# A change to a kernel

A Trainium2 kernel in raw Bass. Each change is traced through the code before it is run; then its result is given, and at the end why.

## The inputs

From the reference program:

~~~python
kernel_name = 'mk_gnn_resnorm_d2_gnn_r32_d7d7f8'
~~~

The reference program's inputs, by name, type and shape:

~~~text
x: float32 [3125, 256]
src: int32 [50000]
dst: int32 [50000]
L0_gnn_W0: float32 [256, 512]
L0_gnn_b0: float32 [256]
L0_gnn_W1: float32 [256, 512]
L0_gnn_b1: float32 [256]
L1_gnn_W_self: float32 [256, 256]
L1_gnn_W_neigh: float32 [256, 256]
~~~

## The kernel

This version passes the check below. Parts that the changes do not touch are left out, as marked.

~~~python
from contextlib import ExitStack
import concourse.bass as bass
from concourse import mybir
N, E, F = 3125, 50000, 256
# ... lines 5 to 17 stand in the diff
MAXK = 32
EPS = 1e-5
NEG = -3.0e38
ROUND = 12582912.0
TG = [7, 6, 6, 6]
TG0 = [0, 7, 13, 19]
F32, F16, I32 = mybir.dt.float32, mybir.dt.float16, mybir.dt.int32
ALU = mybir.AluOpType
ACT = mybir.ActivationFunctionType
X = mybir.AxisListType.X
ds = bass.ds
def gnn(nc, x, src, dst, w0, b0, w1, b1, wself, wneigh, out):
    ctx = ExitStack()
    with ctx:
        sem_names = set()
        def sem(name):
            assert name not in sem_names
            sem_names.add(name)
            return ctx.enter_context(nc.semaphore(name))
        class Arena:
            def __init__(self, at, end):
                self.at, self.end = at, end
            def __call__(self, name, shape, dt):
                size = 2 if dt == F16 else 4
# ... lines 42 to 45 left out
                assert self.at <= self.end, (name, self.at, self.end)
                return t
        keep = Arena((nc.sbuf_base + 31) // 32 * 32, nc.sbuf_usable_end)
        ct_at = keep.at
        ct = keep("ct", [P, NT, N], F16)
# ... lines 51 to 74 stand in the diff
        edges_i = pre("edges_i", [EG, 2, EQ, P], I32)
        edges_f = pre("edges_f", [EG, 2, EQ, P], F32)
# ... lines 77 to 84 stand in the diff
        wcol = pre("wcol", [P, 1], F32)
        cover = pre("cover", [P, CH], F32)
        cover2 = pre("cover2", [P, CH], F32)
# ... lines 88 to 94 stand in the diff
        bcol = pre("bcol", [128, 2], F32)
        junk = pre("junk", [128, 2 * F], F32)
        stat = pre("stat", [128, 8], F32)
        stat_r = pre("stat_r", [8, 2], F32)
        sv = pre("sv", [1, 2, 8], F32)
        sw = pre("sw", [1, 16], F32)
        svi = pre("svi", [1, 8], I32)
        sbits = pre("sbits", [1, 8], I32)
        srow = pre("srow", [1, 6], F32)
# ... lines 104 to 109 left out
        xy = [lay(f"xy{i}", [P, BT, F], F32) for i in range(2)]
        tr_sb = [lay(f"tr_sb{i}", [128, 2, P], F32) for i in range(2)]
        t2 = [lay(f"t2_{i}", [P, F], F32) for i in range(2)]
        hb = [lay(f"hb{i}", [P, F], F32) for i in range(2)]
        part = [lay(f"part{i}", [P, 2 * F], F16) for i in range(2)]
        work = lay("work", [P, F], F32)
        m8 = lay("m8", [P, 8], F32)
# ... lines 117 to 122 stand in the diff
        wt_dram = nc.dram_tensor("wt_dram", (2, 128, 4 * F), F32).ap()
        h1_dram = nc.dram_tensor("h1_dram", (NT, P, F), F32).ap()
        parts_dram = [nc.dram_tensor(f"parts_dram{i}", (NT, P, 2 * F), F16).ap() for i in range(2)]
        z_dram = nc.dram_tensor("z_dram", (NT, P, F), F32).ap()
# ... lines 127 to 137 stand in the diff
        edge_keys, win_lims, lims_rows = sem("edge_keys"), sem("win_lims"), sem("lims_rows")
        keys_t, lims_b, rows_t = sem("keys_t"), sem("lims_b"), sem("rows_t")
        diag_ready = sem("diag_ready")
        wt_psum, wt_copied, wt_stored = sem("wt_psum"), sem("wt_copied"), sem("wt_stored")
# ... lines 142 to 147 stand in the diff
        x_split, x_parts, stats3 = sem("x_split"), sem("x_parts"), sem("stats3")
        deg_done, rdeg_ready = sem("deg_done"), sem("rdeg_ready")
        agg_done, agg_copied = sem("agg_done"), sem("agg_copied")
        tp_done, tp_copied = sem("tp_done"), sem("tp_copied")
        mm_done, bank_read = sem("mm_done"), sem("bank_read")
        relu_ready, lo_ready = sem("relu_ready"), sem("lo_ready")
        part_stored = [sem("part_stored0"), sem("part_stored1")]
        self_loaded, xy_loaded = sem("self_loaded"), [sem("xy_loaded0"), sem("xy_loaded1")]
        wts_loaded, wsn_loaded = [sem("wts_loaded0"), sem("wts_loaded1")], sem("wsn_loaded")
        var_ready, sd_ready, y_ready = sem("var_ready"), sem("sd_ready"), sem("y_ready")
        hn_copied, sparse_ready, sphi_ready, sp_lo = sem("hn_copied"), sem("sparse_ready"), sem("sphi_ready"), sem("sp_lo")
        sp_stored, z_stored = [sem("sp_stored0"), sem("sp_stored1")], sem("z_stored")
        z_ready = sem("z_ready")
        xs_loaded = [[sem(f"xs_loaded{l}_{c}") for c in range(NB)] for l in (2, 3)]
        c_loaded = [sem("c_loaded0"), sem("c_loaded1")]
        n3_done, n3_read = sem("n3_done"), sem("n3_read")
        z_loaded, o_stored = [sem(f"z_loaded{i}") for i in range(BT)], [sem(f"o_stored{i}") for i in range(BT)]
        o_ready, var3, sd3 = sem("o_ready"), sem("var3"), sem("sd3")
        dve_step, act_step, pool_step = sem("dve_step"), sem("act_step"), sem("pool_step")
# ... lines 167 to 170 left out
        phase_of = {p: NB + i for i, p in enumerate(phases2)}
# ... lines 172 to 179 left out
        def _(sp):
            sp.dma_start(edges_i[:, 0], src.rearrange("(g q p) -> q g p", g=EQ, p=P)).then_inc(src_loaded, 16)
            sp.dma_start(edges_i[:, 1], dst.rearrange("(g q p) -> q g p", g=EQ, p=P)).then_inc(dst_loaded, 16)
# ... lines 183 to 186 left out
                         allow_slow_non_contiguous=True).then_inc(b_loaded, 16)
            sp.dma_start(xs32[:, :, :], x.rearrange("(t p) f -> p t f", p=P)).then_inc(x_loaded, 16)
            sp.wait_ge(wt_copied, 4)
            sp.dma_start(wt_dram.rearrange("l p f -> p l f"), w_t[:, :, :, :].rearrange("p l c f -> p l (c f)")
                         ).then_inc(wt_stored, 16)
# ... lines 192 to 198 stand in the diff
                store_slab(t + 1, 1)
            store_slab(NT - 1, 0)
            sp.wait_ge(tr_done, 4 * NT)
            sp.wait_ge(x_split, NT)
            sp.wait_ge(slab_stored[0], 16 * 13)
            sp.wait_ge(slab_stored[1], 16 * 12)
            sp.dma_start(wt_sb[:, :, :].rearrange("p c f -> p (c f)"), wt_dram[0]).then_inc(wts_loaded[0], 16)
            sp.dma_start(bias_sb[:, :], b0.rearrange("(o f) -> o f", o=1).broadcast_to([P, F])).then_inc(wts_loaded[0], 16)
            sp.dma_start(wsn_sb[:, :, 0:F], wself.rearrange("(c p) f -> p c f", p=128)).then_inc(wsn_loaded, 16)
            sp.dma_start(wsn_sb[:, :, F:2 * F], wneigh.rearrange("(c p) f -> p c f", p=128)).then_inc(wsn_loaded, 16)
            def load_self(dram, n):
                sp.dma_start(selfb[:, :, :], dram[ds(n * BT, BT), :, :].rearrange("t p f -> p t f")
                             ).then_inc(self_loaded, 16)
            load_self(x_t, 0)
            def store_h(n, phase):
                for i in range(BT):
                    b = i % 2
                    sp.wait_ge(lo_ready, 5 * phase + i + 1)
                    T = n * BT + i
                    sp.dma_start(parts_dram[0][ds(T, 1), :, :].rearrange("o p n -> (o p) n"), part[b][:, :]
# ... lines 219 to 234 left out
            sp.dma_start(xy[0][:, :, :], x_t[0:BT, :, :].rearrange("t p f -> p t f")).then_inc(xy_loaded[0], 16)
            sp.dma_start(xy[1][:, :, :], x_t[BT:2 * BT, :, :].rearrange("t p f -> p t f")).then_inc(xy_loaded[1], 16)
# ... lines 237 to 245 left out
            sp.dma_start(bias_sb[:, :], b1.rearrange("(o f) -> o f", o=1).broadcast_to([P, F])).then_inc(wts_loaded[1], 16)
            for kind, n in phases2:
# ... lines 248 to 253 left out
                for i in range(BT):
                    b, T = i % 2, n * BT + i
                    sp.wait_ge(z_ready, T + 1)
                    sp.dma_start(z_dram[T], xy[n % 2][:, i, :]).then_inc(z_stored, 16)
# ... lines 258 to 280 left out
            with sp.Fori(0, NB - 1) as g:
# ... lines 282 to 290 left out
        def _(pool):
            nc.gpsimd.iota(iota16[:, :], [[1, KEY]], base=0, channel_multiplier=0,
                           allow_small_or_imprecise_dtypes=True).then_inc(const_ready, 1)
            nc.gpsimd.iota(woff[:, :], [[KEY, NW]], base=0, channel_multiplier=0,
                           allow_small_or_imprecise_dtypes=True).then_inc(const_ready, 1)
            nc.gpsimd.iota(inc_f[:, :], [[1, CH]], base=1, channel_multiplier=0,
                           allow_small_or_imprecise_dtypes=True).then_inc(const_ready, 1)
            nc.gpsimd.iota(rev_f[:, :], [[-1, CH]], base=CH, channel_multiplier=0,
                           allow_small_or_imprecise_dtypes=True).then_inc(const_ready, 1)
            nc.gpsimd.iota(wcol[:, :], [[0, 1]], base=0, channel_multiplier=1,
# ... lines 301 to 320 stand in the diff
                                        scales[0:P, 0:1].broadcast_to([P, F]), ALU.mult).then_inc(pool_step, 1)
                pool.wait_ge(pool_step, step + 2)
                nc.gpsimd.tensor_tensor(xparts[:, F:2 * F], xscaled[:, :], xparts[:, 0:F], ALU.subtract
                                        ).then_inc(pool_step, 1)
                pool.wait_ge(pool_step, step + 3)
                pool.sem_inc(x_parts, 1)
                nc.gpsimd.tensor_copy(xs[:, ds(t, 1), :].rearrange("p o f -> p (o f)"), xparts[:, :]
# ... lines 328 to 334 stand in the diff
            def step(ins):
                done[0] += 1
                ins.then_inc(dve_step, 1)
                dve.wait_ge(dve_step, done[0])
            v = nc.vector
            for j, (s, size) in enumerate(((src_loaded, P), (dst_loaded, W))):
                dve.wait_ge(s, 16)
                step(v.tensor_copy(edges_f[:, j], edges_i[:, j]))
                step(v.tensor_scalar(hi_f[:, j], edges_f[:, j], 1.0 / size, 0.5 / size - 0.5, ALU.mult, ALU.add))
                step(v.tensor_scalar(hi_f[:, j], hi_f[:, j], ROUND, -ROUND, ALU.add, ALU.add))
            v.scalar_tensor_tensor(srcp[:, :, :], hi_f[:, 0], -float(P), edges_f[:, 0], ALU.mult, ALU.add
                                   ).then_inc(edge_keys, 1)
# ... lines 347 to 352 stand in the diff
            for j in range(2):
                for g in range(EQ):
                    last = v.tensor_scalar(wdiag[:, j, g, :], identf[0:EG, 0:EG], wlim[:, j, g:g + 1], None, ALU.mult)
            last.then_inc(diag_ready, 1)
            dve.wait_ge(keys_t, 1)
            v.tensor_copy(srcp_t[:, 0:CH], bank[0][0:P, 0:CH]).then_inc(dve_step, 1)
            done[0] += 1
            step(v.tensor_copy(key_t[:, 0:CH], bank[1][0:P, 0:CH]))
            dve.wait_ge(lims_b, 1)
            step(v.tensor_scalar(cover[:, :], bank[2][0:P, 0:CH], wcol[:, :], None, ALU.is_le))
            step(v.scalar_tensor_tensor(cover2[:, :], bank[3][0:P, 0:CH], wcol[:, :], cover[:, :], ALU.is_ge, ALU.mult))
            step(v.tensor_tensor(cover3[:, :], cover2[:, :], rev_f[:, :], ALU.mult))
            step(v.tensor_tensor(cover4[:, :], cover2[:, :], inc_f[:, :], ALU.mult))
# ... lines 366 to 371 stand in the diff
            v.tensor_scalar(lim[:, 6:7], lim[:, 5:6], 1.0, None, ALU.max).then_inc(win_lims, 1)
            dve.wait_ge(rows_t, 1)
            step(v.memset(rows[:, :, :], 0.0))
# ... lines 375 to 382 stand in the diff
            dve.wait_ge(b_loaded, 16)
            v.tensor_reduce(stat[:, 3:5], bcol[:, :].rearrange("p (h o) -> p h o", o=1), X, ALU.max,
                            apply_absolute_value=True).then_inc(stat_ready, 1)
            dve.wait_ge(wn_loaded, 16)
            v.tensor_reduce(stat[:, 5:7], wn_nat[:, :, :], X, ALU.max, apply_absolute_value=True
                            ).then_inc(stat_ready, 1)
            dve.wait_ge(stat_psum, 1)
            step(v.tensor_reduce(stat_r[:, 0:1], bank[5][0:8, 0:128], X, ALU.max))
            v.tensor_reduce(stat_r[:, 1:2], bank[5][0:8, 0:128], X, ALU.add).then_inc(stat_red, 1)
            dve.wait_ge(stat_row, 1)
            step(v.tensor_copy(sv[:, :, :], bank[6][0:1, 0:16].rearrange("p (a b) -> p a b", a=2)))
# ... lines 394 to 396 left out
            step(v.tensor_tensor(sw[:, 2:3], sw[:, 4:5], sw[:, 0:1], ALU.mult))
            step(v.tensor_tensor(sw[:, 5:6], sw[:, 2:3], sw[:, 1:2], ALU.add))
            step(v.tensor_tensor(sw[:, 3:4], sv[:, 1, 5:6], sv[:, 1, 6:7], ALU.add))
            step(v.tensor_scalar(sw[:, 6:7], sw[:, 3:4], 1.01 * F ** 0.5, None, ALU.mult))
            step(v.tensor_scalar(sw[:, 8:11], sw[:, 4:7], 1e-20, None, ALU.max))
            step(v.tensor_scalar(svi[:, 0:3], sw[:, 8:11].bitcast(I32), 0x7F800000, None, ALU.bitwise_and))
            step(v.tensor_scalar(sbits[:, 0:3], svi[:, 0:3], -1.0, float(268 << 23), ALU.mult, ALU.add))
            step(v.tensor_copy(srow[:, 0:3], sbits[:, 0:3].bitcast(F32)))
            v.tensor_scalar(srow[:, 3:6], svi[:, 0:3].bitcast(F32), 2.0 ** -14, None, ALU.mult).then_inc(scale_row, 1)
# ... lines 406 to 412 stand in the diff
                off = woff[:, ds(w, 1)]
                with dve.Fori(g0, g1) as j:
                    chunk = nc.s_assert_within((j - g0) * G + first, 0, CH,
# ... lines 416 to 422 stand in the diff
            dve.wait_ge(tr_free, 4 * NT + 2)
            step(v.tensor_reduce(rdeg_dst[:, :], deg_part[:, :, :], X, ALU.add))
# ... lines 425 to 432 stand in the diff
                dve.wait_ge(mm_done, Q + 1)
                v.scalar_tensor_tensor(t1[:, :], ps[0:P, 0:F], 1.0, bias_sb[:, :], ALU.mult, ALU.add
                                       ).then_inc(dve_step, 1)
                dve.wait_ge(dve_step, base + 1)
                v.scalar_tensor_tensor(t2[i % 2][:, :], ps[0:P, F:2 * F], rdeg_src[:, ds(T, 1)], t1[:, :],
                                       ALU.mult, ALU.add).then_inc(bank_read, 1)
                dve.wait_ge(bank_read, Q + 1)
            def low_part1(Q, i):
                dve.wait_ge(relu_ready, Q + 1)
                v.scalar_tensor_tensor(part[i % 2][:, F:2 * F], hb[i % 2][:, :], scales[0:P, 1:2],
                                       part[i % 2][:, 0:F], ALU.mult, ALU.subtract).then_inc(lo_ready, 1)
            dve.wait_ge(wts_loaded[0], 32)
            base0 = done[0]
            with dve.Fori(0, NB) as n:
# ... lines 447 to 452 left out
            done[0] = base0 + NT
# ... lines 454 to 475 left out
            def low_part2(n, i):
                T, b = n * BT + i, i % 2
                dve.wait_ge(sphi_ready, T + 1)
                v.scalar_tensor_tensor(part[b][:, F:2 * F], sparse[b][:, :], scales[0:P, 2:3], part[b][:, 0:F],
                                       ALU.mult, ALU.subtract).then_inc(sp_lo, 1)
            def phase_c(n):
                Q0 = BT * phase_of["C", n]
                for i in range(BT):
# ... lines 484 to 488 left out
                    dve.sem_inc(bank_read, 1)
# ... lines 490 to 502 left out
            dve.sem_inc(n3_read, BT)
            with dve.Fori(0, NB) as g:
                for i in range(BT):
                    T = g * BT + i
                    base = base3 + T * 4
# ... lines 508 to 510 left out
                    v.scalar_tensor_tensor(zt, ps[0:P, 0:F], rdeg_dst[:, ds(T, 1)], zt, ALU.mult, ALU.add
                                           ).then_inc(dve_step, 1)
                    dve.wait_ge(dve_step, base + 1)
                    v.scalar_tensor_tensor(zt, ps[0:P, F:2 * F], rdeg_dst[:, ds(T, 1)], zt, ALU.mult, ALU.add
                                           ).then_inc(dve_step, 1)
                    dve.wait_ge(dve_step, base + 2)
                    v.bn_stats(st6[i % 2][:, :], zt).then_inc(dve_step, 1)
                    dve.wait_ge(dve_step, base + 3)
                    dve.sem_inc(stats3, 1)
                    v.bn_aggr(mv[i % 2][:, :], st6[i % 2][:, :]).then_inc(var3, 1)
                    dve.wait_ge(sd3, T + 1)
                    v.reciprocal(sd[i % 2][:, 1:2], sd[i % 2][:, 0:1]).then_inc(dve_step, 1)
                    dve.wait_ge(dve_step, base + 4)
                    dve.wait_ge(o_stored[i], g * 16)
                    v.tensor_scalar(xy[1][:, i, :], zt, mv[i % 2][:, 0:1], sd[i % 2][:, 1:2],
                                    ALU.subtract, ALU.mult).then_inc(o_ready, 1)
                    dve.wait_ge(o_ready, T + 1)
                    dve.sem_inc(n3_read, 1)
        @block.scalar
        def _(act):
            a = nc.scalar
            act.wait_ge(w_loaded, 32)
            act.wait_ge(const_ready, NCONST)
# ... lines 534 to 537 left out
            act.sem_inc(act_sums, 1)
            for l in range(2):
                for h in range(2):
                    act.wait_ge(wt_psum, 2 * l + h + 1)
                    b = bank[6 + h]
                    a.activation(w_t[:, l, :, h * 128:(h + 1) * 128],
                                 b[:, :].rearrange("p (c o) -> p c o", c=4), ACT.Copy).then_inc(wt_copied, 1)
            act.sem_inc(win_free, 2)
            act.sem_inc(tr_free, 2)
# ... lines 547 to 561 stand in the diff
            def tr_copy(t):
                for g in range(4):
                    act.wait_ge(tr_done, 4 * t + g + 1)
                    a.activation(ct[:, ds(t, 1), TG0[g] * P:(TG0[g] + TG[g]) * P].rearrange("p o (b s) -> p (o b) s", s=P),
# ... lines 566 to 580 stand in the diff
            act.wait_ge(slab_stored[1], 16 * 12)
            act.wait_ge(x_split, NT)
            def agg_copy(k, n, par, l):
                act.wait_ge(agg_done, k + 1)
                for f in range(2):
                    for h, (lo, wd) in enumerate(((0, H0), (H0, H1))):
                        last = a.activation(nt_sb[par][:, f, lo:lo + wd], agg[f][h][:, 0:wd], ACT.Copy,
                                            scale=scales[:, 3 + l:4 + l])
                last.then_inc(agg_copied, 1)
# ... lines 590 to 660 left out
            with act.Fori(0, NB) as g:
# ... lines 662 to 665 left out
        def _(pe):
            mm = nc.tensor.matmul
            pe.wait_ge(const_ready, NCONST)
            for j, (m, b) in enumerate(((srcp, bank[0]), (key, bank[1]))):
                pe.wait_ge(edge_keys, j + 1)
                for g in range(EQ):
                    last = nc.tensor.transpose(b[0:P, g * EG:(g + 1) * EG], m[:, g, :], identf[0:EG, 0:EG])
            last.then_inc(keys_t, 1)
# ... lines 674 to 680 stand in the diff
            for l in range(2):
                for h in range(2):
                    if l:
                        pe.wait_ge(wt_copied, h + 1)
                    for c in range(4):
# ... lines 686 to 694 stand in the diff
            pe.wait_ge(stat_red, 1)
            pe.wait_ge(wt_copied, 4)
            mm(bank[6][0:1, 0:8], stat_r[:, 0:1], identf[0:8, 0:8], start=True, stop=True)
            mm(bank[6][0:1, 8:16], stat_r[:, 1:2], identf[0:8, 0:8], start=True, stop=True).then_inc(stat_row, 1)
            pe.wait_ge(scale_row, 1)
# ... lines 700 to 710 stand in the diff
                g0 = pe.value_load(table[0:1, 1, ds(w, 1)], min_val=0, max_val=NW * CH)
                g1 = pe.value_load(table[0:1, 1, ds(w + 1, 1)], min_val=0, max_val=NW * CH)
                pe.wait_ge(win_free, w + 1)
                for k in range(G):
                    pe.wait_ge(hot_ready, g0 * G + k + 1)
                    job(q, k, k == 0, False)
                with pe.If(g0 + 1 < g1):
                    with pe.Fori(g0 + 1, g1) as j:
                        for k in range(G):
                            pe.wait_ge(hot_ready, j * G + k + 1)
                            job(q, k, False, False)
            def transposes(t, par):
                pe.wait_ge(win_free, WT * t + WT + 2)
# ... lines 724 to 747 stand in the diff
                def one(t, start, stop):
                    for h, (lo, wd) in enumerate(((0, H0), (H0, H1))):
                        for f in range(2):
                            for p in range(2):
                                if isinstance(t, int):
                                    lhs = xs[:, t, p * F + f * 128:p * F + f * 128 + 128]
                                    rhs = ct[:, t, ds(n * BT * P + lo, wd)]
                                else:
                                    lhs = xs[:, ds(t, 1), p * F + f * 128:p * F + f * 128 + 128].rearrange("p o f -> p (o f)")
                                    rhs = ct[:, ds(t, 1), ds(n * BT * P + lo, wd)].rearrange("p o f -> p (o f)")
                                last = mm(agg[f][h][:, 0:wd], lhs, rhs, start=start and p == 0, stop=stop and p == 1,
                                          skip_group_check=True)
                    return last
                if parts is None:
                    one(0, True, False)
                    with pe.Fori(1, NT - 1) as t:
# ... lines 764 to 772 left out
            def transpose_tile(Q, tile):
                pe.wait_ge(tp_copied, Q)
                for c in range(2):
                    last = nc.tensor.transpose(tp[:, c, :], tile[:, c * 128:(c + 1) * 128], identf[0:P, 0:P])
                last.then_inc(tp_done, 1)
            def products(n, Q0, nt, selfs):
                pe.wait_ge(self_loaded, selfs * 16)
                transpose_tile(Q0, selfb[:, 0, :])
                for i in range(BT):
# ... lines 782 to 786 left out
                    for c in range(2):
                        mm(ps[0:P, 0:F], tr_sb[i % 2][:, c, :], wt_sb[:, c, :], start=c == 0, stop=c == 1,
                           skip_group_check=True)
                    for c in range(2):
                        last = mm(ps[0:P, F:2 * F], nt[:, c, i * P:(i + 1) * P], wt_sb[:, 2 + c, :],
# ... lines 792 to 797 stand in the diff
                aggregate(n, n)
                products(n - 1, (n - 1) * BT, nt_sb[0], n)
                aggregate(n + 1, n + 1)
                products(n, n * BT, nt_sb[1], n + 1)
            pe.wait_ge(agg_copied, NB)
# ... lines 803 to 805 left out
            def sparse_products(n):
                Q0 = BT * phase_of["C", n]
                pe.wait_ge(y_ready, n * BT + 1)
                transpose_tile(Q0, xy[n % 2][:, 0, :])
                for i in range(BT):
                    if i + 1 < BT:
                        pe.wait_ge(y_ready, n * BT + i + 2)
                        transpose_tile(Q0 + i + 1, xy[n % 2][:, i + 1, :])
                    pe.wait_ge(tp_copied, Q0 + i + 1)
                    pe.wait_ge(bank_read, free_at(Q0 + i, i))
                    for c in range(2):
                        last = mm(dense[i % 2][0:P, :], tr_sb[i % 2][:, c, :], wsn_sb[:, c, :], start=c == 0, stop=c == 1)
                    last.then_inc(mm_done, 1)
# ... lines 819 to 834 left out
            for g0, g1, s, cnt in ((0, 3, c_loaded[0], 48), (3, NB, c_loaded[1], 32)):
                pe.wait_ge(s, cnt)
                with pe.Fori(g0, g1) as g:
                    for i in range(BT):
                        T = g * BT + i
                        pe.wait_ge(n3_read, T + 1)
                        for b in range(NT):
                            last = mm(bank[i][0:P, :], ct[:, ds(T, 1), b * P:(b + 1) * P].rearrange("p o d -> p (o d)"),
                                      xs[:, b, :], start=b == 0, stop=b == NT - 1)
                        last.then_inc(n3_done, 1)
# ... lines 845 to 860 left out
~~~

## The check

Each version is built for the chip and then run in the instruction-level simulator with its race detector on. The run must end, and the outputs must be finite and agree with the reference within bounds. A version can fail by a data race, a semaphore race, a deadlock, NaN or inf, wrong values, a read of memory that it has not written, or a refusal by the build. The simulator fills memory that was never written with NaN and refuses most reads of bytes that still belong to an earlier tile.

## Change 1, to the kernel above

~~~diff
--- before.py
+++ after.py
@@ -5,13 +5,18 @@
 P = 125
 NT = N // P
 CH = E // P
+SLAB = N + 3
 G = 4
 W = 25
 WT = P // W
 NW = N // W
+S = 5
+SH = 63
 KEY = NT * W
 B0W = 13
 EQ, EG = 4, CH // 4
+DQ = 4
+DR = (NT + DQ - 1) // DQ
 BT = 5
 NB = NT // BT
 H0, H1 = 313, 312
@@ -51,24 +56,29 @@
         xs = keep("xs", [P, NT, 2 * F], F16)
         identf = keep("identf", [128, 128], F32)
         ident16 = keep("ident16", [P, P], F16)
-        ones16 = keep("ones16", [P, 1], F16)
+        sel8 = keep("sel8", [P, DR, 8], F16)
         onesf = keep("onesf", [1, 128], F32)
         scales = keep("scales", [128, 6], F32)
-        rdeg_src = keep("rdeg_src", [P, NT], F32)
+        rdeg_src = keep("rdeg_src", [P, DR * DQ], F32)
         rdeg_dst = keep("rdeg_dst", [P, NT], F32)
         deg_part = keep("deg_part", [P, NT, 4], F32)
         epsb = keep("epsb", [P, 1], F32)
         xs32 = xs[:, :, :].bitcast(F32)
         shared_at = keep.at
         bld = Arena(shared_at, nc.sbuf_usable_end)
-        slab = [bld(f"slab{i}", [P, NT, P], F16) for i in range(2)]
-        key_hot = [bld(f"key_hot{k}", [P, KEY], F16) for k in range(G)]
-        src_hot = [bld(f"src_hot{k}", [P, P], F16) for k in range(G)]
+        slab = [bld(f"slab{i}", [P, SLAB], F16) for i in range(2)]
+        slab3 = [t[:, 0:N].rearrange("p (b d) -> p b d", d=P) for t in slab]
+        src_hot2 = [bld(f"src_hot{i}", [P, S, 128], F16) for i in range(2)]
+        key_hot2 = [bld(f"key_hot{i}", [P, S, KEY], F16) for i in range(2)]
+        src_hot = [src_hot2[0][:, k, :] for k in range(G)]
+        key_hot = [key_hot2[0][:, k, :] for k in range(G)]
+        job_key = bld("job_key", [P, NW, S], F32)
+        job_src = bld("job_src", [P, NW, S], F32)
         iota16 = bld("iota16", [P, KEY], F16)
         key_t = bld("key_t", [P, CH + G], F32)
         srcp_t = bld("srcp_t", [P, CH + G], F32)
         woff = bld("woff", [P, NW], F32)
-        table = bld("table", [1, 2, 128], I32)
+        table = bld("table", [1, 3, 128], I32)
         xscaled = bld("xscaled", [P, F], F32)
         xparts = bld("xparts", [P, 2 * F], F16)
         pre = Arena(ct_at, ct_at + NT * N * 2)
@@ -77,8 +87,17 @@
         hi_f = pre("hi_f", [EG, 2, EQ, P], F32)
         srcp = pre("srcp", [EG, EQ, P], F32)
         key = pre("key", [EG, EQ, P], F32)
+        jcol = pre("jcol", [EG, EQ, P], F32)
         wlim = pre("wlim", [EG, 2, EQ], F32)
-        onesq = pre("onesq", [EG, P], F32)
+        onesq = pre("onesq", [P, P], F32)
+        gather_k = [pre(f"gather_k{i}", [EG, EQ, P], F16) for i in range(3)]
+        chunk_no = pre("chunk_no", [EG, EQ], F32)
+        slot_no = pre("slot_no", [EG, NW, S], F32)
+        fdiag = pre("fdiag", [P, NW], F32)
+        firsts = pre("firsts", [EG, NW], F32)
+        want = pre("want", [EG, NW, S], F32)
+        pick = pre("pick", [EG, EQ, NW, S], F16)
+        jwin = pre("jwin", [P, NW, S], F32)
         wdiag = pre("wdiag", [EG, 2, EQ, EG], F32)
         inc_f = pre("inc_f", [P, CH], F32)
         rev_f = pre("rev_f", [P, CH], F32)
@@ -88,7 +107,7 @@
         cover3 = pre("cover3", [P, CH], F32)
         cover4 = pre("cover4", [P, CH], F32)
         lim = pre("lim", [P, 8], F32)
-        rows = pre("rows", [1, 4, 128], F32)
+        rows = pre("rows", [1, 5, 128], F32)
         w_nat = pre("w_nat", [128, 2, 2, 2 * F], F32)
         w_t = pre("w_t", [128, 2, 4, F], F32)
         wn_nat = pre("wn_nat", [128, 2, F], F32)
@@ -117,6 +136,7 @@
         st6 = [lay(f"st6_{i}", [P, 6], F32) for i in range(2)]
         mv = [lay(f"mv{i}", [P, 2], F32) for i in range(2)]
         sd = [lay(f"sd{i}", [P, 2], F32) for i in range(2)]
+        deg_rows = xy[1][0:8, 0:2, :].rearrange("p i f -> p (i f)")[:, 0:DQ * P]
         t1 = work
         sparse = t2
         c_dram = nc.dram_tensor("c_dram", (NT, P, N), F16).ap()
@@ -127,11 +147,11 @@
         x_t = x.rearrange("(t p) f -> t p f", p=P)
         out_t = out.rearrange("(t p) f -> t p f", p=P)
         bank = [ctx.enter_context(nc.psum_tensor(f"bank{i}", [128, 512], F32)) for i in range(8)]
+        pick_bank = [[bank[0], bank[1]], [bank[2], bank[3]], [bank[4], bank[5]]]
         tr16 = [bank[4 + i][:, :].bitcast(F16).rearrange("p (k c) -> p k c", c=128) for i in range(2)]
         agg = [[bank[0], bank[1]], [bank[2], bank[3]]]
         tp = bank[4][:, 0:2 * P].rearrange("p (c n) -> p c n", c=2)
         dense = [bank[5], bank[6]]
-        degb = bank[7]
         const_ready = sem("const_ready")
         src_loaded, dst_loaded = sem("src_loaded"), sem("dst_loaded")
         x_loaded, w_loaded, wn_loaded, b_loaded = sem("x_loaded"), sem("w_loaded"), sem("wn_loaded"), sem("b_loaded")
@@ -142,6 +162,9 @@
         stat_ready, stat_psum, stat_red, stat_row = sem("stat_ready"), sem("stat_psum"), sem("stat_red"), sem("stat_row")
         scale_row, scale_psum, scale_ready = sem("scale_row"), sem("scale_psum"), sem("scale_ready")
         table_ready, act_sums = sem("table_ready"), sem("act_sums")
+        first_rows, picked, job_table = sem("first_rows"), sem("picked"), sem("job_table")
+        firsts_b, fdiag_ready = sem("firsts_b"), sem("fdiag_ready")
+        win_hot, win_done, deg_summed, deg_copied = sem("win_hot"), sem("win_done"), sem("deg_summed"), sem("deg_copied")
         hot_ready, jobs_done = sem("hot_ready"), sem("jobs_done")
         win_free, tr_done, tr_free = sem("win_free"), sem("tr_done"), sem("tr_free")
         slab_stored = [sem("slab_stored0"), sem("slab_stored1")]
@@ -192,7 +215,7 @@
             def store_slab(t, par):
                 sp.wait_ge(win_free, WT * t + WT + 2)
                 sp.dma_start(c_dram[ds(t, 1), :, :].rearrange("o p n -> (o p) n"),
-                             slab[par][:, :, :].rearrange("p b d -> p (b d)")).then_inc(slab_stored[par], 16)
+                             slab[par][:, 0:N]).then_inc(slab_stored[par], 16)
             with sp.Fori(0, NT // 2) as m:
                 t = m * 2
                 store_slab(t, 0)
@@ -301,20 +324,28 @@
                            allow_small_or_imprecise_dtypes=True).then_inc(const_ready, 1)
             nc.gpsimd.memset(identf[:, :], 0.0).then_inc(pool_step, 1)
             nc.gpsimd.memset(ident16[:, :], 0.0).then_inc(pool_step, 1)
-            nc.gpsimd.memset(ones16[:, :], 1.0).then_inc(const_ready, 1)
+            nc.gpsimd.memset(sel8[:, :, :], 0.0).then_inc(pool_step, 1)
+            for i in range(2):
+                nc.gpsimd.memset(slab[i][:, N:SLAB], 0.0).then_inc(const_ready, 1)
+            nc.gpsimd.iota(chunk_no[:, :], [[EG, EQ]], base=0, channel_multiplier=1,
+                           allow_small_or_imprecise_dtypes=True).then_inc(const_ready, 1)
+            nc.gpsimd.iota(slot_no[:, :, :], [[0, NW], [1, S]], base=0, channel_multiplier=0,
+                           allow_small_or_imprecise_dtypes=True).then_inc(const_ready, 1)
             nc.gpsimd.memset(onesf[:, :], 1.0).then_inc(const_ready, 1)
             nc.gpsimd.memset(onesq[:, :], 1.0).then_inc(const_ready, 1)
             nc.gpsimd.memset(epsb[:, :], EPS).then_inc(const_ready, 1)
             nc.gpsimd.memset(key_t[:, CH:CH + G], -1.0).then_inc(const_ready, 1)
             nc.gpsimd.memset(srcp_t[:, CH:CH + G], 0.0).then_inc(const_ready, 1)
             nc.gpsimd.memset(stat[:, :], 0.0).then_inc(const_ready, 1)
-            pool.wait_ge(pool_step, 2)
+            pool.wait_ge(pool_step, 3)
+            nc.gpsimd.affine_select(out=sel8[:, :, :], in_=sel8[:, :, :], compare_op=ALU.not_equal, fill=1.0, base=0,
+                                    pattern=[[1, DR], [-1, 8]], channel_multiplier=0).then_inc(const_ready, 1)
             for m, n in ((identf, 128), (ident16, P)):
                 nc.gpsimd.affine_select(out=m[:, :], in_=m[:, :], compare_op=ALU.not_equal, fill=1.0, base=0,
                                         pattern=[[-1, n]], channel_multiplier=1).then_inc(const_ready, 1)
             pool.wait_ge(scale_ready, 1)
             with pool.Fori(0, NT) as t:
-                step = 2 + 3 * t
+                step = 3 + 3 * t
                 nc.gpsimd.tensor_tensor(xscaled[:, :], xs32[:, ds(t, 1), :].rearrange("p o f -> p (o f)"),
                                         scales[0:P, 0:1].broadcast_to([P, F]), ALU.mult).then_inc(pool_step, 1)
                 nc.gpsimd.tensor_tensor(xparts[:, 0:F], xs32[:, ds(t, 1), :].rearrange("p o f -> p (o f)"),
@@ -328,7 +359,7 @@
                                       ).then_inc(x_split, 1)
                 pool.wait_ge(x_split, t + 1)
                 pool.sem_inc(x_parts, 1)
-        NCONST = 14
+        NCONST = 18
         @block.vector
         def _(dve):
             done = [0]
@@ -347,6 +378,11 @@
             step(v.scalar_tensor_tensor(key[:, :, :], hi_f[:, 1], float(KEY - W), edges_f[:, 1], ALU.mult, ALU.add))
             v.scalar_tensor_tensor(key[:, :, :], hi_f[:, 0], float(W), key[:, :, :], ALU.mult, ALU.add
                                    ).then_inc(edge_keys, 1)
+            v.tensor_copy(gather_k[0][:, :, :], hi_f[:, 1]).then_inc(edge_keys, 1)
+            step(v.scalar_tensor_tensor(jcol[:, :, :], hi_f[:, 1], -float(W), edges_f[:, 1], ALU.mult, ALU.add))
+            step(v.scalar_tensor_tensor(jcol[:, :, :], hi_f[:, 0], float(W), jcol[:, :, :], ALU.mult, ALU.add))
+            v.tensor_scalar(gather_k[1][:, :, :], jcol[:, :, :], 1.0, None, ALU.add).then_inc(edge_keys, 1)
+            v.tensor_copy(gather_k[2][:, :, :], srcp[:, :, :]).then_inc(edge_keys, 1)
             step(v.tensor_reduce(wlim[:, 0, :], hi_f[:, 1], X, ALU.min))
             step(v.tensor_reduce(wlim[:, 1, :], hi_f[:, 1], X, ALU.max))
             dve.wait_ge(const_ready, NCONST)
@@ -366,6 +402,7 @@
             step(v.tensor_reduce(lim[:, 0:1], cover3[:, :], X, ALU.max))
             step(v.tensor_reduce(lim[:, 1:2], cover4[:, :], X, ALU.max))
             step(v.tensor_scalar(lim[:, 2:3], lim[:, 0:1], -1.0, float(CH), ALU.mult, ALU.add))
+            v.tensor_scalar(fdiag[:, :], identf[0:P, 0:NW], lim[:, 2:3], None, ALU.mult).then_inc(fdiag_ready, 1)
             step(v.tensor_tensor(lim[:, 3:4], lim[:, 1:2], lim[:, 2:3], ALU.subtract))
             step(v.tensor_scalar(lim[:, 4:5], lim[:, 3:4], 1.0 / G, (G - 1.0) / G + 0.5 / G - 0.5, ALU.mult, ALU.add))
             step(v.tensor_scalar(lim[:, 5:6], lim[:, 4:5], ROUND, -ROUND, ALU.add, ALU.add))
@@ -375,8 +412,34 @@
             step(v.memset(rows[:, 3, :], 1.0))
             step(v.tensor_copy(rows[:, 0, 0:NW], bank[4][0:1, 0:NW]))
             step(v.tensor_copy(rows[:, 2, 0:NW], bank[4][0:1, 128:128 + NW]))
+            step(v.tensor_reduce(rows[:, 4, 0:1], bank[4][0:1, 256:256 + NW], X, ALU.max))
             step(v.tensor_tensor_scan(rows[:, 1, 1:NW + 1], rows[:, 3, 0:NW], rows[:, 2, 0:NW], 0.0, ALU.mult, ALU.add))
-            v.tensor_copy(table[:, :, :], rows[:, 0:2, :]).then_inc(table_ready, 1)
+            step(v.tensor_copy(table[:, 0:2, :], rows[:, 0:2, :]))
+            v.tensor_copy(table[:, 2, 0:1], rows[:, 4, 0:1]).then_inc(table_ready, 1)
+            dve.wait_ge(firsts_b, 1)
+            step(v.tensor_copy(firsts[:, :], bank[5][0:EG, 0:NW]))
+            step(v.tensor_tensor(want[:, :, :], slot_no[:, :, :],
+                                 firsts[:, :].rearrange("p (w o) -> p w o", o=1).broadcast_to([EG, NW, S]), ALU.add))
+            for g in range(EQ):
+                last = v.tensor_scalar(pick[:, g, :, :], want[:, :, :], chunk_no[:, g:g + 1], None, ALU.is_equal)
+            last.then_inc(first_rows, 1)
+            dve.wait_ge(picked, 1)
+            for h, (w0_, w1_) in enumerate(((0, SH), (SH, NW))):
+                n = (w1_ - w0_) * S
+                v.tensor_copy(jwin[:, w0_:w1_, :].rearrange("p w s -> p (w s)"), pick_bank[0][h][0:P, 0:n]
+                              ).then_inc(dve_step, 1)
+                v.tensor_copy(job_src[:, w0_:w1_, :].rearrange("p w s -> p (w s)"), pick_bank[2][h][0:P, 0:n]
+                              ).then_inc(dve_step, 1)
+                done[0] += 2
+            dve.wait_ge(dve_step, done[0])
+            for h, (w0_, w1_) in enumerate(((0, SH), (SH, NW))):
+                n = (w1_ - w0_) * S
+                step(v.scalar_tensor_tensor(job_key[:, w0_:w1_, :].rearrange("p w s -> p (w s)"),
+                                            jwin[:, w0_:w1_, :].rearrange("p w s -> p (w s)"), float(KEY),
+                                            pick_bank[1][h][0:P, 0:n], ALU.mult, ALU.add))
+            v.scalar_tensor_tensor(job_key[:, :, :], job_key[:, :, :], -1.0,
+                                   woff[:, :].rearrange("p (w o) -> p w o", o=1).broadcast_to([P, NW, S]),
+                                   ALU.add, ALU.subtract).then_inc(job_table, 1)
             dve.wait_ge(x_loaded, 16)
             v.tensor_reduce(stat[0:P, 0:1], xs32[:, :, :].rearrange("p t f -> p (t f)"), X, ALU.max,
                             apply_absolute_value=True).then_inc(stat_ready, 1)
@@ -406,7 +469,26 @@
             dve.wait_ge(scale_psum, 1)
             v.tensor_copy(scales[:, :], bank[7][:, 0:6]).then_inc(scale_ready, 1)
             dve.wait_ge(table_ready, 1)
-            with dve.Fori(0, NW) as w:
+            dve.wait_ge(job_table, 1)
+            def quick_hots(w, b):
+                dve.wait_ge(win_done, w + 1)
+                v.tensor_tensor(src_hot2[b][:, :, :],
+                                iota16[:, 0:128].rearrange("p (o a) -> p o a", o=1).broadcast_to([P, S, 128]),
+                                job_src[:, ds(w, 1), :].rearrange("p w (s o) -> p (w s) o", o=1).broadcast_to([P, S, 128]),
+                                ALU.is_equal)
+                for s in range(S):
+                    last = v.tensor_scalar(key_hot2[b][:, s, :], iota16[:, :],
+                                           job_key[:, ds(w, 1), s:s + 1].rearrange("p w s -> p (w s)"), None, ALU.is_equal)
+                last.then_inc(win_hot, 1)
+            most = dve.value_load(table[0:1, 2, 0:1], min_val=0, max_val=CH)
+            quick = dve.If(most < S + 1)
+            with quick:
+                with dve.Fori(0, NW // 4) as m:
+                    for j in range(4):
+                        quick_hots(m * 4 + j, j % 2)
+                quick_hots(NW - 1, 0)
+            slow = dve.If(most > S)
+            with slow, dve.Fori(0, NW) as w:
                 first = dve.value_load(table[0:1, 0, ds(w, 1)], min_val=0, max_val=CH)
                 g0 = dve.value_load(table[0:1, 1, ds(w, 1)], min_val=0, max_val=NW * CH)
                 g1 = dve.value_load(table[0:1, 1, ds(w + 1, 1)], min_val=0, max_val=NW * CH)
@@ -416,7 +498,7 @@
                                                skip_runtime_bounds_check_because="groups cover whole chunks up to the padding")
                     for k in range(G):
                         dve.wait_ge(jobs_done, j * G + k + 1)
-                        v.tensor_scalar(src_hot[k][:, :], iota16[:, 0:P], srcp_t[:, ds(chunk + k, 1)], None,
+                        v.tensor_scalar(src_hot[k][:, 0:P], iota16[:, 0:P], srcp_t[:, ds(chunk + k, 1)], None,
                                         ALU.is_equal)
                         v.tensor_scalar(key_hot[k][:, :], iota16[:, :], off, key_t[:, ds(chunk + k, 1)], ALU.add,
                                         ALU.is_equal).then_inc(hot_ready, 1)
@@ -425,8 +507,14 @@
             step(v.tensor_scalar(rdeg_dst[:, :], rdeg_dst[:, :], 1.0, None, ALU.max))
             step(v.reciprocal(rdeg_dst[:, :], rdeg_dst[:, :]))
             step(v.tensor_scalar(rdeg_dst[:, :], rdeg_dst[:, :], scales[0:P, 5:6], None, ALU.mult))
-            dve.wait_ge(deg_done, NT)
-            step(v.tensor_scalar(rdeg_src[:, :], degb[0:P, 0:NT], 1.0, None, ALU.max))
+            dve.wait_ge(deg_summed, 1)
+            dve.wait_ge(slab_stored[0], 16 * 13)
+            dve.wait_ge(slab_stored[1], 16 * 12)
+            dve.wait_ge(x_split, NT)
+            v.tensor_copy(deg_rows, bank[7][0:8, 0:DQ * P]).then_inc(deg_copied, 1)
+            dve.wait_ge(deg_done, 1)
+            step(v.tensor_scalar(rdeg_src[:, :].rearrange("p (j q) -> p j q", q=DQ),
+                                 bank[7][0:P, 0:DQ * 8].rearrange("p (q j) -> p j q", j=8)[:, 0:DR, :], 1.0, None, ALU.max))
             step(v.reciprocal(rdeg_src[:, :], rdeg_src[:, :]))
             def affine(T, Q, i, base):
                 ps = dense[i % 2]
@@ -547,15 +635,18 @@
             act.wait_ge(table_ready, 1)
             act.wait_ge(wt_stored, 16)
             act.wait_ge(scale_ready, 1)
-            def win_copy(t, par, u):
+            def win_copy(t, par, u, quick):
                 w = t * WT + u
-                g1 = act.value_load(table[0:1, 1, ds(w + 1, 1)], min_val=0, max_val=NW * CH)
-                act.wait_ge(jobs_done, g1 * G + G)
+                if quick:
+                    act.wait_ge(win_done, w + 3)
+                else:
+                    g1 = act.value_load(table[0:1, 1, ds(w + 1, 1)], min_val=0, max_val=NW * CH)
+                    act.wait_ge(jobs_done, g1 * G + G)
                 if u == 0:
                     act.wait_ge(slab_stored[par], t * 8 if par == 0 else (t - 1) * 8)
                 q = (par + u) % 2
-                out0 = slab[par][:, 0:B0W, u * W:(u + 1) * W]
-                out1 = slab[par][:, B0W:NT, u * W:(u + 1) * W]
+                out0 = slab3[par][:, 0:B0W, u * W:(u + 1) * W]
+                out1 = slab3[par][:, B0W:NT, u * W:(u + 1) * W]
                 a.activation(out0, bank[2 * q][0:P, 0:B0W * W].rearrange("p (b d) -> p b d", d=W), ACT.Copy)
                 a.activation(out1, bank[2 * q + 1][0:P, 0:(NT - B0W) * W].rearrange("p (b d) -> p b d", d=W),
                              ACT.Copy).then_inc(win_free, 1)
@@ -566,15 +657,21 @@
                                  tr16[g % 2][0:P, 0:TG[g], 0:P], ACT.Copy,
                                  accum_out=deg_part[:, ds(t, 1), g:g + 1].rearrange("p o g -> p (o g)")
                                  ).then_inc(tr_free, 1)
-            for u in range(WT):
-                win_copy(0, 0, u)
-            with act.Fori(0, NT // 2) as m:
-                t = m * 2 + 1
-                for par, tt in ((1, t), (0, t + 1)):
-                    win_copy(tt, par, 0)
-                    tr_copy(tt - 1)
-                    for u in range(1, WT):
-                        win_copy(tt, par, u)
+            def copies(quick):
+                for u in range(WT):
+                    win_copy(0, 0, u, quick)
+                with act.Fori(0, NT // 2) as m:
+                    t = m * 2 + 1
+                    for par, tt in ((1, t), (0, t + 1)):
+                        win_copy(tt, par, 0, quick)
+                        tr_copy(tt - 1)
+                        for u in range(1, WT):
+                            win_copy(tt, par, u, quick)
+            most = act.value_load(table[0:1, 2, 0:1], min_val=0, max_val=CH)
+            with act.If(most < S + 1):
+                copies(True)
+            with act.If(most > S):
+                copies(False)
             tr_copy(NT - 1)
             act.wait_ge(tr_done, 4 * NT)
             act.wait_ge(slab_stored[0], 16 * 13)
@@ -674,7 +771,7 @@
             pe.wait_ge(diag_ready, 1)
             for j in range(2):
                 for g in range(EQ):
-                    last = mm(bank[2 + j][0:P, g * EG:(g + 1) * EG], onesq[:, :], wdiag[:, j, g, :],
+                    last = mm(bank[2 + j][0:P, g * EG:(g + 1) * EG], onesq[0:EG, :], wdiag[:, j, g, :],
                               start=True, stop=True)
             last.then_inc(lims_b, 1)
             pe.wait_ge(w_loaded, 32)
@@ -686,9 +783,21 @@
                         last = nc.tensor.transpose(bank[6 + h][:, c * 128:(c + 1) * 128],
                                                    w_nat[:, l, h, c * 128:(c + 1) * 128], identf[:, :])
                     last.then_inc(wt_psum, 1)
+            pe.wait_ge(fdiag_ready, 1)
+            mm(bank[5][0:EG, 0:NW], onesq[:, 0:EG], fdiag[:, :], start=True, stop=True).then_inc(firsts_b, 1)
             pe.wait_ge(win_lims, 1)
             mm(bank[4][0:1, 0:P], lim[:, 2:3], identf[0:P, 0:P], start=True, stop=True)
-            mm(bank[4][0:1, 128:128 + P], lim[:, 6:7], identf[0:P, 0:P], start=True, stop=True).then_inc(rows_t, 1)
+            mm(bank[4][0:1, 128:128 + P], lim[:, 6:7], identf[0:P, 0:P], start=True, stop=True)
+            mm(bank[4][0:1, 256:256 + P], lim[:, 3:4], identf[0:P, 0:P], start=True, stop=True).then_inc(rows_t, 1)
+            pe.wait_ge(first_rows, 1)
+            pe.wait_ge(edge_keys, 5)
+            for i in range(3):
+                for h, (w0_, w1_) in enumerate(((0, SH), (SH, NW))):
+                    for g in range(EQ):
+                        last = mm(pick_bank[i][h][0:P, 0:(w1_ - w0_) * S], gather_k[i][:, g, :],
+                                  pick[:, g, w0_:w1_, :].rearrange("p w s -> p (w s)"), start=g == 0, stop=g == EQ - 1)
+            last.then_inc(picked, 1)
+            pe.wait_ge(job_table, 1)
             pe.wait_ge(stat_ready, 3)
             pe.wait_ge(act_sums, 1)
             nc.tensor.transpose(bank[5][0:8, 0:128], stat[:, :], identf[:, :]).then_inc(stat_psum, 1)
@@ -700,11 +809,23 @@
             mm(bank[7][:, 0:6], onesf[:, :], srow[:, :], start=True, stop=True).then_inc(scale_psum, 1)
             pe.wait_ge(table_ready, 1)
             pe.sem_inc(jobs_done, G)
+            pe.sem_inc(win_done, 2)
             def job(q, k, start, stop):
                 pe_kw = dict(start=start, stop=stop, skip_group_check=True)
-                mm(bank[2 * q][0:P, 0:B0W * W], src_hot[k][:, :], key_hot[k][:, 0:B0W * W], **pe_kw)
-                mm(bank[2 * q + 1][0:P, 0:(NT - B0W) * W], src_hot[k][:, :], key_hot[k][:, B0W * W:KEY], **pe_kw
+                mm(bank[2 * q][0:P, 0:B0W * W], src_hot[k][:, 0:P], key_hot[k][:, 0:B0W * W], **pe_kw)
+                mm(bank[2 * q + 1][0:P, 0:(NT - B0W) * W], src_hot[k][:, 0:P], key_hot[k][:, B0W * W:KEY], **pe_kw
                    ).then_inc(jobs_done, 1)
+            def quick_window(t, par, u):
+                w = t * WT + u
+                q = b = (par + u) % 2
+                pe.wait_ge(win_hot, w + 1)
+                pe.wait_ge(win_free, w + 1)
+                for s in range(S):
+                    kw = dict(start=s == 0, stop=s == S - 1, skip_group_check=True)
+                    mm(bank[2 * q][:, 0:B0W * W], src_hot2[b][:, s, :], key_hot2[b][:, s, 0:B0W * W], **kw)
+                    last = mm(bank[2 * q + 1][:, 0:(NT - B0W) * W], src_hot2[b][:, s, :],
+                              key_hot2[b][:, s, B0W * W:KEY], **kw)
+                last.then_inc(win_done, 1)
             def window(t, par, u):
                 w = t * WT + u
                 q = (par + u) % 2
@@ -724,24 +845,38 @@
                 for g in range(4):
                     pe.wait_ge(tr_free, 4 * t + g + 1)
                     for i in range(TG[g]):
-                        last = nc.tensor.transpose(tr16[g % 2][0:P, i, 0:P], slab[par][:, TG0[g] + i, :], ident16[:, :])
+                        last = nc.tensor.transpose(tr16[g % 2][:, i, 0:P],
+                                                   slab[par][:, (TG0[g] + i) * P:(TG0[g] + i) * P + 128], ident16[:, :])
                     last.then_inc(tr_done, 1)
-            for u in range(WT):
-                window(0, 0, u)
-            with pe.Fori(0, NT // 2) as m:
-                t = m * 2 + 1
-                for par, tt in ((1, t), (0, t + 1)):
-                    window(tt, par, 0)
-                    transposes(tt - 1, 1 - par)
-                    for u in range(1, WT):
-                        window(tt, par, u)
+            def windows(one_window):
+                for u in range(WT):
+                    one_window(0, 0, u)
+                with pe.Fori(0, NT // 2) as m:
+                    t = m * 2 + 1
+                    for par, tt in ((1, t), (0, t + 1)):
+                        one_window(tt, par, 0)
+                        transposes(tt - 1, 1 - par)
+                        for u in range(1, WT):
+                            one_window(tt, par, u)
+            most = pe.value_load(table[0:1, 2, 0:1], min_val=0, max_val=CH)
+            with pe.If(most < S + 1):
+                windows(quick_window)
+            with pe.If(most > S):
+                windows(window)
             transposes(NT - 1, 0)
             pe.wait_ge(tr_free, 4 * NT + 2)
             pe.wait_ge(scale_ready, 1)
-            with pe.Fori(0, NT) as b:
-                for t in range(NT):
-                    last = mm(degb[0:P, ds(b, 1)], ct[:, t, ds(b * P, P)], ones16[:, :], start=t == 0, stop=t == NT - 1)
-                last.then_inc(deg_done, 1)
+            def degree_sums(t, first, end):
+                for j in range(DR):
+                    wd = min(DQ, NT - DQ * j) * P
+                    rhs = ct[:, ds(t, 1), j * DQ * P:j * DQ * P + wd].rearrange("p o f -> p (o f)")
+                    last = mm(bank[7][0:8, 0:wd], sel8[:, j, :], rhs, start=first and j == 0, stop=end and j == DR - 1,
+                              skip_group_check=True)
+                return last
+            degree_sums(0, True, False)
+            with pe.Fori(1, NT - 1) as t:
+                degree_sums(t, False, False)
+            degree_sums(NT - 1, False, True).then_inc(deg_summed, 1)
             pe.wait_ge(x_split, NT)
             def aggregate(k, n, parts=None):
                 pe.wait_ge(agg_copied, k)
@@ -792,6 +927,11 @@
                                   start=c == 0, stop=c == 1, skip_group_check=True)
                     last.then_inc(mm_done, 1)
             aggregate(0, 0)
+            pe.wait_ge(deg_copied, 1)
+            for g in range(DQ):
+                last = nc.tensor.transpose(bank[7][0:P, g * 8:(g + 1) * 8], deg_rows[:, g * P:(g + 1) * P],
+                                           identf[0:8, 0:8])
+            last.then_inc(deg_done, 1)
             pe.wait_ge(wts_loaded[0], 32)
             with pe.Fori(0, NB // 2) as m:
                 n = m * 2 + 1
~~~

### Trace

1. Hunks in order.
- Constants SLAB=3128, S=5, SH=63, DQ=4, DR=7.
- `sel8` replaces `ones16`; `rdeg_src` becomes [P,28]. The slabs are padded. Double hot buffers, `job_key`, `job_src`, and a third `table` row appear. The pre arena gains `jcol`, `gather_k`, `pick`, `jwin` and others.
- `deg_rows` aliases `xy[1]`; `pick_bank` uses banks 0-5; `degb` goes; nine semaphores are added.
- `store_slab` takes `0:N`; Pool constants change and NCONST becomes 18.
- DVE computes gathers, firsts, picks, job tables, the quick/slow branches and the degree path.
- ACT gets `copies(quick)`. PE gets the firsts and pick matmuls, `quick_window`, 128-wide transposes, `degree_sums` and the degree transposes.

2. Constants. Does 18 match? Iotas: iota16, woff, inc_f, rev_f, wcol = 5. Pads 2, `chunk_no` and `slot_no` 2, then onesf, onesq, epsb, key_t, srcp_t, stat 6, giving 15. Three affine_selects give 18. `pool_step` gets three memsets, and `step = 3 + 3 * t` follows. The count agrees. `sel8` pattern value is j-c, so 1.0 falls at c=j.

3. Space. Build arena: slabs 12512, src_hot2 2560, key_hot2 12500, job tables 5000, iota16 1250, key_t and srcp_t 3232, woff 500, table 1536, xscaled and xparts 2048: 41138 bytes plus padding. Kept data is about 184000, hence about 225000 in all. Would that pass 208 KiB? The later `lay` arena starts at the same place: xy 10240, tr_sb 2000, t2, hb and part 6144, work 1024. The buffers `selfb`, `wt_sb`, `wsn_sb`, `bias_sb` and two `nt_sb` are declared on lines left out; their uses imply about 14300 plus up to 10000. On that reading the passing layout already reaches about 227000, so the limit is not 212992. The exact declarations are hidden, so this stays a residual risk. The pre arena is well below 156250 bytes.

4. Overlay of pre on `ct`. Could ACT write `ct` while `pick` or `gather_k` is being read? ACT waits `scale_ready`. DVE issues that after `job_table`, itself after `picked`, which the last gather matmul raises. The firsts matmul and the rows matmuls precede it on PE. Reads are over.

5. Gathers. `edge_keys` goes 1, 2, then 3, 4, 5, and PE waits 5 before picking. `gather_k[2]` reads `srcp`, written without its own step. Two later `step(jcol)` waits have passed, and each waits for a later DVE instruction behind it in the strict FIFO. Values: window 0..124, column+1 1..625, source 0..124, all exact in fp16.

6. Firsts. `onesq[:, 0:EG]` [125,100] with `fdiag` [125,125] gives 100x125 in bank 5. `fdiag` is read after `fdiag_ready`; `lim[:, 2:3]` was stepped. `chunk_no` = 100g+p matches the edge layout "(g q p) -> q g p". `pick` is one-hot.

7. Pick banks. Widths are 315 and 310 columns, within 512. Before PE writes banks 0-5 it waits `first_rows`. By then DVE has stepped the reads of banks 0-3 (keys, cover), 4 (rows) and 5 (firsts). After picking, PE waits `job_table` before the stat transpose into bank 5; DVE's reads of banks 0-5 were all waited on by then. No bank conflict.

8. Job key. (625·win + col + 1) - 1 - 625w equals col for an edge of window w. For another window it is below 0 or at least 625. An unpicked slot gives -1-625w, never matching. A window that no chunk covers has first=400 and picks nothing. Slots past the window's end hold edges of other windows, also unmatched. A count above 5 takes the slow branch: `most` is the maximum of `lim[:, 3:4]`, last+1-first.

9. Build order as a cycle? PE needs `fdiag_ready`, which DVE raises before `rows_t`. DVE needs `firsts_b` after `table_ready`, and PE issues that before rows. PE waits `stat_ready` only after `job_table`, and DVE computes stats after `job_table`. It progresses.

10. Quick loop. `win_done` starts at 2.
- w=0 and w=1: DVE waits 1 and 2, already met.
- w=2: it waits 3, which window 0's last matmul raises; that guards buffer 0.
- w=62: it waits 63, windows through 60 done.
- w=124: the explicit `quick_hots(NW - 1, 0)` uses b=0.

PE's b=(par+u)%2 equals w%2, as w=5t+u. ACT waits w+3, window w finished. PE waits `win_free` w+1: two initial plus w-1 copies, so window w-2's banks are read. All three parities agree. PSUM starts at s==0 in each bank, and the two halves use separate banks.

11. Wide transposes. Last block: 3000 to 3128, exactly SLAB; the pads are memset under `const_ready`. Other blocks read into the next block, already copied because of `win_free` WT*t+WT+2. The extra output rows 125-127 are not read. Does an odd count of 125 harm? The word's other half becomes zero at column 125, outside the `0:P` read.

12. Slow path. `src_hot` views use k<4 of five slots and `0:P`; `jobs_done` is still seeded G. Counts unchanged.

13. Degrees. j=0 starts over 500 columns of rows 0-7; later j add inside those columns. Start clears the bits once; loops run t=0, 1..23, 24. Row 6 columns beyond 125 and row 7 hold zeros from the other selectors, so no unwritten read. `stop` covers only 125 columns, but the flag has no effect per the Trainium skill's PSUM page, and `skip_group_check=True` is given.

14. `deg_rows`. It overlays build buffers. DVE waits `deg_summed` (PE finished slab and hots), both slab stores and `x_split`. ACT's table reads ended before the final transposes. PE transposes after `deg_copied`; bank 7's read is complete. Output [125, q*8+j] maps to `rdeg_src` j*4+q = block. SP's reload of `xy[1]` follows phase-one stores, which need `rdeg_src`. ACT's `agg_copy` does not need DVE's degrees.

15. Operands. The `tensor_tensor` mixes fp16 iota with an fp32 broadcast; the engine computes in fp32, and both sit in SBUF at partition 0. Each `scalar_tensor_tensor` has one PSUM input.

16. Weighing. No certain fault was found. The riskiest new access is `deg_rows` on shared bytes, closed by `dve.wait_ge(deg_summed, 1)` with the slab and `x_split` waits. Remaining doubts are SBUF size and builder rules. The forecast is a pass.

Verdict before the run: it passes the check (chance of passing: 84 in 100).

### Result

The version passed the check.

## Why change 1 passed

A near version failed with a data race:

~~~text
PsumBankConflict: PSUM bank conflict (core 0): PE WRITE(bank6) and the earlier DVE READ(bank6) both use PSUM bank 6, partitions 0-31, and nothing orders them: the earlier instruction is DVE instruction #834 and engine PE is only synchronized with DVE instructions through #833.
Prior Instruction I-1086 : DVE TensorScalarPtr wait:S[deg_done]>=1 out=[dt.float32@rdeg_src_56_set:[[28, 125], [1, 28]]] in=[dt.float32@bank6_set:[[512, 125], [1, 7], [8, 4]], 1] op0=AluOpType.max reverse0=False op1=AluOpType.bypass reverse1=False apply_transpose=False is_tensor_scalar_addr=False is_scalar_tensor_tensor=False is_tensor_tensor_scan=False negate_second_output=False  update:S[dve_step]++1
[cut]
~~~

From that version to this one:

~~~diff
--- before.py
+++ after.py
@@ -515,5 +515,5 @@
             dve.wait_ge(deg_done, 1)
             step(v.tensor_scalar(rdeg_src[:, :].rearrange("p (j q) -> p j q", q=DQ),
-                                 bank[6][0:P, 0:DQ * 8].rearrange("p (q j) -> p j q", j=8)[:, 0:DR, :], 1.0, None, ALU.max))
+                                 bank[7][0:P, 0:DQ * 8].rearrange("p (q j) -> p j q", j=8)[:, 0:DR, :], 1.0, None, ALU.max))
             step(v.reciprocal(rdeg_src[:, :], rdeg_src[:, :]))
             def affine(T, Q, i, base):
@@ -930,5 +930,5 @@
             pe.wait_ge(deg_copied, 1)
             for g in range(DQ):
-                last = nc.tensor.transpose(bank[6][0:P, g * 8:(g + 1) * 8], deg_rows[:, g * P:(g + 1) * P],
+                last = nc.tensor.transpose(bank[7][0:P, g * 8:(g + 1) * 8], deg_rows[:, g * P:(g + 1) * P],
                                            identf[0:8, 0:8])
             last.then_inc(deg_done, 1)
~~~

The easiest place to break is the PSUM bank that takes the transposed degree sums. PE writes them after `aggregate(0, 0)`, and DVE reads them into `rdeg_src` after `deg_done`. In the printed lines PE waits for nothing that specifically follows that read before it starts `products`.

`dense = [bank[5], bank[6]]`, so products with odd i write bank 6. The near version put the transposes and the read in `bank[6]`. Its message names DVE #834, which waits `deg_done`, and a later PE write to bank 6, with PE synchronized only through #833. #833 is likely the `deg_rows` copy that raises `deg_copied`, and the PE write is likely the first odd product.

Here both use `bank[7]`. No later printed PE line writes it: `agg` holds banks 0 to 3, `tp` bank 4, `dense` 5 and 6, and the last phase `bank[i]` with i below 5. Within bank 7, `pe.wait_ge(deg_copied, 1)` orders the transposes behind DVE's copy of the sums. The earlier scale read is closed by `pe.wait_ge(scale_ready, 1)`.

The deciding rule is the message's: two engines on one bank and the same partitions need an order. The Trainium skill's PSUM page gives the chip's rule per bank and 32-partition quadrant.

The trace in hindsight. The forecast was right. Steps 13 and 14 came nearest: they follow bank 7 through sums, copy, transposes and read, and step 14 says "bank 7's read is complete" for the copy. Neither asks what PE writes next while DVE's `rdeg_src` read may be open, which is where the near version failed. Step 16 instead ranked `deg_rows` as riskiest.

One sentence is false as written. Step 15 says that each `scalar_tensor_tensor` has one PSUM input, but the two that write `jcol` and the last one that writes `job_key` read SBUF only. At most one PSUM input is what the code shows, and that is what the rule asks, so the slip is harmless. The recount gives 18 constants, 41138 build bytes, windows 0 to 60 done at `win_done` 63, and a last slice of 3000 to 3128.

Step 3's space doubt rested on left-out declarations; the pass settles that it fits and that the builder accepts the operands. Step 14's order of the `xy[1]` reload leaned partly on left-out lines.

To carry over. When a change parks a small result in a PSUM bank between phases, list every later access to that bank by another engine, reads included, and find either the wait that follows the last read or proof that no such access exists.
